# Rescheduling of the ScalarE and VectorE work that forms, splits and stores the half-product left operands of gather chunk 1

A Trainium2 kernel in raw Bass, reviewed for correctness before it was run.

## The reference

~~~python
import numpy as np
import jax
import jax.numpy as jnp
def _softmax(x, axis=-1):
    return jax.nn.softmax(x, axis=axis)
def _gelu(x):
    return jax.nn.gelu(x, approximate=True)
def _silu(x):
    return jax.nn.silu(x)
def _sigmoid(x):
    return jax.nn.sigmoid(x)
def _layernorm(x, axis=-1, eps=1e-05):
    m = jnp.mean(x, axis=axis, keepdims=True)
    v = jnp.var(x, axis=axis, keepdims=True)
    return (x - m) / jnp.sqrt(v + eps)
def _scatter_add(tgt, idx, src, axis=0):
    return tgt.at[idx].add(src)
def _segment_sum(src, seg, n):
    return jax.ops.segment_sum(src, seg, n)
kernel_name = 'mk_gnn_resnorm_d2_gnn_r8_790b30'
def setup_inputs(seed: int=0):
    np.random.seed(seed)
    _w = jnp.asarray
    def _rec_inputs():
        import jax
        import jax.numpy as jnp
        _gk = jax.random.key(seed)
        x = -0.0002117 + 1 * jax.random.normal(jax.random.fold_in(_gk, 1), (1250, 1024), jnp.float32)
        src = jax.random.randint(jax.random.fold_in(_gk, 2), (20000,), 0, 1250, jnp.int32)
        dst = jax.random.randint(jax.random.fold_in(_gk, 3), (20000,), 0, 1250, jnp.int32)
        _o = jnp.argsort(dst, stable=True)
        src = src[_o]
        dst = dst[_o]
        return (x, src, dst)
    x, src, dst = _rec_inputs()
    def _L0_gnn_setup():
        import jax, jax.numpy as jnp
        import numpy as np
        N_NODES = 3125
        N_EDGES = 50000
        D = 1024
        def _sage_layer(h, edge_src, edge_dst, deg_inv, W_self, W_neigh, b):
            msg = h[edge_src]
            agg = jax.ops.segment_sum(msg, edge_dst, num_segments=h.shape[0])
            mean = agg * deg_inv[:, None]
            return h @ W_self + mean @ W_neigh + b
        key = jax.random.key(seed)
        ks = jax.random.split(key, 8)
        s = 1.0 / np.sqrt(D)
        return {'x': jax.random.normal(ks[0], (N_NODES, D), dtype=jnp.float32), 'edge_src': jax.random.randint(ks[1], (N_EDGES,), 0, N_NODES, dtype=jnp.int32), 'edge_dst': jax.random.randint(ks[2], (N_EDGES,), 0, N_NODES, dtype=jnp.int32), 'W_self0': jax.random.normal(ks[3], (D, D), dtype=jnp.float32) * s, 'W_neigh0': jax.random.normal(ks[4], (D, D), dtype=jnp.float32) * s, 'b0': jnp.zeros((D,), dtype=jnp.float32), 'W_self1': jax.random.normal(ks[5], (D, D), dtype=jnp.float32) * s, 'W_neigh1': jax.random.normal(ks[6], (D, D), dtype=jnp.float32) * s, 'b1': jnp.zeros((D,), dtype=jnp.float32)}
    _L0_gnn_all = _L0_gnn_setup()
    _L0_gnn_in = {k: v for k, v in _L0_gnn_all.items() if k in ('W_self0', 'W_neigh0', 'b0', 'W_self1', 'W_neigh1', 'b1')}
    del _L0_gnn_all
    def _L1_gnn_setup():
        import jax, jax.numpy as jnp
        import numpy as np
        N = 2500
        E = 40000
        D_IN = 1024
        D_OUT = 1024
        key = jax.random.key(seed)
        k1, k2, k3, k4 = jax.random.split(key, 4)
        x = jax.random.normal(k1, (N, D_IN), dtype=jnp.float32)
        edge_index = jax.random.randint(k2, (2, E), 0, N, dtype=jnp.int64)
        W = jax.random.normal(k3, (D_OUT, D_IN), dtype=jnp.float32) * (1.0 / np.sqrt(D_IN))
        b = jax.random.normal(k4, (D_OUT,), dtype=jnp.float32) * 0.01
        return {'x': x, 'edge_index': edge_index, 'W': W, 'b': b}
    _L1_gnn_all = _L1_gnn_setup()
    _L1_gnn_in = {k: v for k, v in _L1_gnn_all.items() if k in ('W', 'b')}
    del _L1_gnn_all
    return {'x': x, 'src': src, 'dst': dst, 'L0_gnn_W_self0': _L0_gnn_in['W_self0'], 'L0_gnn_W_neigh0': _L0_gnn_in['W_neigh0'], 'L0_gnn_b0': _L0_gnn_in['b0'], 'L0_gnn_W_self1': _L0_gnn_in['W_self1'], 'L0_gnn_W_neigh1': _L0_gnn_in['W_neigh1'], 'L0_gnn_b1': _L0_gnn_in['b1'], 'L1_gnn_W': _L1_gnn_in['W'], 'L1_gnn_b': _L1_gnn_in['b']}
def reference(x, src, dst, L0_gnn_W_self0, L0_gnn_W_neigh0, L0_gnn_b0, L0_gnn_W_self1, L0_gnn_W_neigh1, L0_gnn_b1, L1_gnn_W, L1_gnn_b):
    import jax
    import jax.numpy as jnp
    def _L0_gnn_ref(x, edge_src, edge_dst, W_self0, W_neigh0, b0, W_self1, W_neigh1, b1):
        import jax, jax.numpy as jnp
        import numpy as np
        N_NODES = 3125
        N_EDGES = 50000
        D = 1024
        def _sage_layer(h, edge_src, edge_dst, deg_inv, W_self, W_neigh, b):
            msg = h[edge_src]
            agg = jax.ops.segment_sum(msg, edge_dst, num_segments=h.shape[0])
            mean = agg * deg_inv[:, None]
            return h @ W_self + mean @ W_neigh + b
        N = x.shape[0]
        deg = jax.ops.segment_sum(jnp.ones_like(edge_dst, dtype=x.dtype), edge_dst, num_segments=N)
        deg_inv = 1.0 / jnp.maximum(deg, 1.0)
        h = jax.nn.relu(_sage_layer(x, edge_src, edge_dst, deg_inv, W_self0, W_neigh0, b0))
        out = _sage_layer(h, edge_src, edge_dst, deg_inv, W_self1, W_neigh1, b1)
        return out
    def _L1_gnn_ref(x, edge_index, W, b):
        import jax, jax.numpy as jnp
        import numpy as np
        N = 2500
        E = 40000
        D_IN = 1024
        D_OUT = 1024
        num_nodes = x.shape[0]
        self_idx = jnp.arange(num_nodes, dtype=edge_index.dtype)
        ei = jnp.concatenate([edge_index, jnp.stack([self_idx, self_idx], axis=0)], axis=1)
        row, col = (ei[0], ei[1])
        h = jnp.einsum('nd,od->no', x, W) + b
        deg = jnp.zeros((num_nodes,), dtype=h.dtype).at[row].add(1.0)
        deg_inv_sqrt = deg ** (-0.5)
        norm = deg_inv_sqrt[row] * deg_inv_sqrt[col]
        msg = norm[:, None] * h[col]
        out = jax.ops.segment_sum(msg, row, num_segments=num_nodes)
        return out
    edge_index = jnp.stack([src, dst])
    x = _layernorm(x + _L0_gnn_ref(x, src, dst, L0_gnn_W_self0, L0_gnn_W_neigh0, L0_gnn_b0, L0_gnn_W_self1, L0_gnn_W_neigh1, L0_gnn_b1), axis=-1)
    x = _layernorm(x + _L1_gnn_ref(x, edge_index, L1_gnn_W, L1_gnn_b), axis=-1)
    return x
_drawn_inputs = setup_inputs
def setup_inputs(seed=0):
    import zlib
    import numpy as np
    out = dict(_drawn_inputs(seed))
    spreads = {'L0_gnn_b0': (0.0, 0.1), 'L0_gnn_b1': (0.0, 0.1)}
    factors = {'L1_gnn_b': 6.73}
    for name, (base, spread) in spreads.items():
        noise = np.random.default_rng([zlib.crc32(name.encode()), seed]).standard_normal(out[name].shape)
        drawn = base * np.exp(spread * noise) if base else spread * noise
        out[name] = jnp.asarray(drawn.astype(out[name].dtype))
    for name, factor in factors.items():
        out[name] = (out[name] * factor).astype(out[name].dtype)
    return out
~~~

## The kernel before

This version passed the check below.

Parts that the change does not touch are left out, as marked.

~~~python
from contextlib import ExitStack
import concourse.bass as bass
from concourse import mybir
P = 128
T = 128
EP = 125
BANK = 512
WINDOW = 48
NO_NODE = 4095
SKIP = 1 << 22
KEY_SHIFT = 2048
EPS = 1e-5
F32 = mybir.dt.float32
F32R = mybir.dt.float32r
I32 = mybir.dt.int32
ACT = mybir.ActivationFunctionType
ALU = mybir.AluOpType
AX_X = mybir.AxisListType.X
def build(nc, x, src, dst, w_self0, w_neigh0, b0, w_self1, w_neigh1, b1, w_gcn, b_gcn, out):
    N, D = x.shape
    E = src.shape[0]
    NT = -(-N // T)
    LAST = N - (NT - 1) * T
    KD = D // P
    EC = E // EP
    GROUPS = NT
    RUN = EC // GROUPS
    HALO = RUN + 2 * WINDOW
    PER = NT * T
    PW = 2 * T
    PANEL = PER * PW
    PSIZE = NT * PW
    CELLS = PER * PER
    PAD_E = E + 2 * WINDOW
    KEY_LOAD, PAIR_KEYS = 1000, 8
    WIDE = 4 * T
    assert D == KD * P and E == EC * EP and EC == GROUPS * RUN and PER * KD == NT * D
    assert N < KEY_SHIFT - 1 and SKIP > CELLS and WIDE == BANK and KD == 8 and NT == 10
    CHUNKS = ((0, 2), (2, 4), (6, 2), (8, 2))
    CHUNKS0 = ((0, 4), (4, 4), (8, 2))
    NEEDS = (3, 7, 9, GROUPS)
    LATE_K = (4, 5, 6, 7, 0, 1, 2, 3)
    BLOCK_ORDER = (6, 4, 5, 7, 0, 1, 2, 3)
    MEAN1_PAIRS = (1, 2, 0, 1, 2, 0, 1, 2, 0, 2)
    SHARED = 5
    N0, S0, GCN = range(3)
    HALF = NT // 2
    KH = KD // 2
    HD = D // 2
    XOP = HALF * KH * 2 * T
    WOP = KH * 2 * HD
    OPS = NT * D
    PRODUCT_BANKS = ((0, 1, 2, 3, 4), (0, 1, 2, 3, 4), (5, 6, 7, 0, 1), (2, 3, 4, 5, 6), (7, 0, 1, 2, 3), (7, 0, 1, 2, 3), (4, 5, 6, 7, 0))
    assert NT == 2 * HALF and KD == 2 * KH and HALF == 5 and XOP + WOP <= OPS and HD == BANK
    with ExitStack() as ctx:
        def sb(name, shape, dt):
            return ctx.enter_context(nc.sbuf_tensor(name, shape, dt))
        def sem(name):
            return ctx.enter_context(nc.semaphore(name))
        def sems(name, n):
            return [sem(f"{name}{i}") for i in range(n)]
        def dram(name, shape, dt=F32):
            return nc.dram_tensor(name, shape, dt, kind="Internal").ap()
# ... lines 64 to 74 left out
        U_AT, WX_AT, R_AT, E_AT, END = (base + n for n in (0, 81920, 163840, 188416, 197120))
# ... lines 76 to 127 left out
        ps = ctx.enter_context(nc.psum_tensor("ps", [P, 8, BANK], F32))
# ... lines 129 to 131 left out
        E_WORDS = GROUPS * HALO
        EDGES_AT, KEYS_AT = 6 * D, 7 * D + BANK
# ... lines 134 to 136 left out
        ZERO_RUN = CELLS // P // 4
# ... lines 138 to 143 left out
        XT_AT = KD * 2 * D
# ... lines 145 to 185 left out
        spare_row = third_hi[:, :]
        halves = [[buf[:, 0:7 * T].rearrange("p (i j) -> p i j", j=T) for buf in bufs]
                  for bufs in ((outb[:, 0, :], outb[:, 1, :]), (raw[:, 0, :], dinv_row[:, :, :].rearrange("p a j -> p (a j)")),
                               (spare_row, bias))]
# ... lines 190 to 206 left out
        GCN_ORDER = (0, 1, 8, 6, 7, 3, 2, 5, 4, 9)
        PAIRS = ((2, 3), (4, 5))
        PLAIN = (0, 1, 8, 6, 7, 9)
        G_ORDER = (0, 4, 1, 5, 2, 6, 3, 7)
        HALF_BANKS = ((1, 0, 5), (3, 2, 4))
        LEFT_PLACE = (0, 1, 5, 2, 6, 3, 4)
# ... lines 213 to 224 left out
        PAIR_BEFORE = (8, 6)
        def xt_turn(t):
            return [i for i in PLAIN if i % 2 == t % 2].index(t) + 1
        def places_free(n):
            if n % 3 == 2:
                return [(left_stored[0], 16 * (4 + 2 * (n // 3)))]
# ... lines 231 to 271 left out
        block_in = sems("block_in", 4)
        left_hi = sem("left_hi")
        left_lo = sem("left_lo")
        left_sum = sem("left_sum")
# ... lines 276 to 283 left out
        stage_in = sems("stage_in", 3)
        stage_sum = sem("stage_sum")
        self_added = sem("self_added")
        u1_hi_done = sem("u1_hi_done")
# ... lines 288 to 329 left out
        yd_lo_done = sem("yd_lo_done")
        g_full = sem("g_full")
        g_hi_done = sem("g_hi_done")
        g_free = sem("g_free")
# ... lines 334 to 346 left out
        H_BLOCKS = [(c, d) for c in range(4) for d in range(KD)]
# ... lines 348 to 355 left out
        def fetch_free(m):
            return m - 3 if m < 2 * KD else 2 * KD - 3 + m % 8 // 2 if m < 3 * KD else m - 7
        def node_cols(chunk):
            return min(chunk[1] * T, N - chunk[0] * T)
        def xk_count(i):
            return 16 * (i // 4 + 1 + max(0, i // 4 - 2 * KD // 4 + 1))
        def lines(chunk):
            t0, n = chunk
            return slice(t0 * T, (t0 + n) * T)
        def node_rows(t):
# ... lines 366 to 376 left out
        def _(sp):
# ... lines 378 to 428 left out
            for k in range(4):
                sp.wait_ge(w_lo_done, KD * S0)
                load_w(S0, k)
            for i, (c, k) in enumerate(S0_STEPS):
                t0, n = CHUNKS0[c]
                if i == 2:
# ... lines 435 to 460 left out
            sp.wait_ge(xt_turned, NT)
            for m, (c, d) in enumerate(H_BLOCKS):
                for i in [S0_BLOCKS.index((b, d)) for b in {0: (0,), 1: (0, 1), 2: (1,), 3: (2,)}[c]]:
                    sp.wait_ge(s0_stored[i % 4], 16 * (i // 4 + 1))
# ... lines 465 to 519 left out
            for c in range(1, 4):
                if c == 3:
                    sp.wait_ge(g_full, KD * 2)
                    sp.wait_ge(s_step, NT * 2)
                load_panels(adj_out, c, m2_panels[c], m2_full)
# ... lines 525 to 537 left out
            def load_left(t, where):
                if xt_turn(t) > 1:
                    sp.wait_ge(xt_full[t % 2], 16 * (xt_turn(t) - 1))
                sp.dma_start(where.bitcast(F32), xt_scr[t, :, :, :]).then_inc(xt_full[t % 2], 16)
            sp.wait_ge(g_full, KD * 3)
            sp.wait_ge(s_step, NT * 3)
            for j in range(4):
# ... lines 545 to 550 left out
            load_w(GCN, 7)
            sp.wait_ge(g_full, KD * 4)
            sp.wait_ge(s_step, NT)
            for s in range(2):
                sp.wait_ge(stored[s], 16 * NT // 2)
            load_rest(0)
            load_rest(1)
            for i, (r, c) in enumerate(((0, 1), (1, 1), (0, 0), (1, 0))):
                sp.dma_start(w_block[i], wt_scr[r * HD:(r + 1) * HD, c * HD:(c + 1) * HD].rearrange("(k p) j -> p k j", p=P)
                             ).then_inc(block_in[i], 16)
# ... lines 561 to 594 left out
        def _(pool):
# ... lines 596 to 598 left out
            nc.gpsimd.affine_select(out=ident[:, :], in_=ident[:, :], compare_op=ALU.not_equal, fill=1.0, base=0,
                                    pattern=[[-1, P]], channel_multiplier=1).then_inc(ident_ready, 1)
            for i, ids in enumerate((dst, src)):
                pool.dma_start(edges_scr[i, WINDOW:WINDOW + E].rearrange("(p c) -> p c", c=EC), ids.rearrange("(p c) -> p c", c=EC)
                               ).then_inc(edges_copied, 16)
# ... lines 604 to 609 left out
            pool.wait_ge(w_hi_done, 2)
            for i, where in enumerate((e_dst, e_src)):
                windows = bass.AP(tensor=edges_scr.tensor, offset=i * PAD_E, ap=[[RUN, EP], [RUN * EP, GROUPS], [1, HALO]])
                pool.dma_start(where[0:EP, :, :], windows).then_inc(edges_in, 16)
            def clear(table, done):
                runs = table.rearrange("(p a j) o -> a p (j o)", a=4, j=ZERO_RUN)
                for a in range(4):
                    pool.dma_start(runs[a, :, :], zeros).then_inc(done, 16)
            pool.wait_ge(pool_set, 3)
            pool.wait_ge(w_hi_done, KD)
            clear(adj_in, cleared_in)
            def put(table, index, counts, j, done):
                pool.indirect_dma_start(
                    table, bass.IndirectOffsetOnAxis(ap=index[0:EP, j:j + 1], axis=0), counts[0:EP, j:j + 1], None,
                    bounds_check=CELLS - 1, oob_is_err=False).then_inc(done, 16)
            pool.wait_ge(ones_ready, 4)
            pool.wait_ge(flag_ready, 1)
# ... lines 627 to 663 left out
        def _(act):
# ... lines 665 to 674 left out
            def split_hi(l, k):
# ... lines 676 to 680 left out
                elif l == GCN and k == 5:
                    act.wait_ge(g_full, 2 * KD)
                    act.wait_ge(s_step, 2 * NT)
                elif l == GCN:
                    act.wait_ge(g_full, 32)
                    act.wait_ge(s_step, 4 * NT)
                nc.scalar.activation(w_row(l, k, 0), raw_slots[raw_slot[l, k]], ACT.Copy).then_inc(w_hi_done, 1)
# ... lines 688 to 718 left out
            act.wait_ge(b0c_ready, 1)
            for i, (c, d) in enumerate(S0_BLOCKS):
                act.wait_ge(s0_full, i + 1)
                if i == 0:
# ... lines 723 to 735 left out
            def left_high(i):
# ... lines 737 to 744 left out
                elif i == 6:
                    act.wait_ge(h_done, KD * 4)
                    act.wait_ge(pad_zero, 1)
                nc.scalar.activation(left_op[i % 2][:, :, :, 0, :], lefts[i], ACT.Copy).then_inc(left_hi, 1)
            def right_high(n):
                g, i = n // 7, n % 7
# ... lines 751 to 767 left out
            def evict_11(g, p):
                act.wait_ge(product, HALF * (7 * g + 1) + p + 1)
                nc.scalar.activation(result[g][:, p, 0:HD], ps[:, product_bank(g, 0, p), :], ACT.Copy).then_inc(bank_copied, 1)
            for m, (c, d) in enumerate(H_BLOCKS):
                act.wait_ge(h_sum, m + 1)
                t0 = CHUNKS[c][0]
# ... lines 774 to 784 left out
                for p in range(HALF):
                    if i == 0:
                        keep_first(g, p)
                    elif i == 1:
                        evict_11(g, p)
                    if p == 0 and n + 1 < 14:
                        right_high(n + 1)
                if n == 12:
                    for t0 in (0, HALF):
                        u1_high(0, t0)
            for t0 in (0, HALF):
                u1_high(1, t0)
            def root(t, n):
                act.wait_ge(mv_done, n + 1)
                nc.scalar.activation(std[:, t % 2:t % 2 + 1], mv[:, t % 2, 1:2], ACT.Sqrt, bias=eps[:, 0:1]).then_inc(std_done, 1)
            for t in range(NT):
                root(t, t)
                act.wait_ge(norm_done, t + 1)
                act.dma_start(y_scr[node_rows(t), :], outb[0:rows(t), t % 2, :]).then_inc(stored[t % 2], 16)
                if t == 0:
                    act.wait_ge(u1_lo_done, 4)
                nc.scalar.activation(yd_of(t)[:, 0, :], outb[:, t % 2, :], ACT.Copy, scale=dscale[:, t:t + 1]).then_inc(yd_hi_done, 1)
                if 1 <= t <= KD:
                    k = t - 1
                    act.wait_ge(wt_turned, k + 1)
                    nc.scalar.activation(late[:, k % 2, :], pair_bank(3), ACT.Copy).then_inc(wt_copied, 1)
                    act.wait_ge(wt_copied, k + 1)
                    act.dma_start(wt_scr.rearrange("(k p) o -> p k o", p=P)[:, :, k * P:(k + 1) * P],
                                  late[:, k % 2, :].rearrange("p (k o) -> p k o", k=KD)).then_inc(wt_stored[k % 2], 16)
            def store_g(m):
                c, d = H_BLOCKS[m]
                t0, n = CHUNKS[c]
                act.wait_ge(g_hi_done, (m if c == 0 else m - KD) + 1)
                act.wait_ge(g_free, m + 1)
                act.dma_start(xt_scr[t0:t0 + n, :, d, :].rearrange("t p j -> p t j"), g_out[m % 4][:, 0:n, :, :].rearrange("p n h j -> p n (h j)")
                              ).then_inc(g_stored[m % 4], 16)
            def store_halves(n):
                c, i, pair = units[n]
                act.wait_ge(left_lo, 8 + n)
                for h in range(2):
                    act.dma_start(halves_scr[pair, :, :, i, h * T:(h + 1) * T].rearrange("i p j -> p i j"), halves[n % 3][h]
                                  ).then_inc(left_stored[0] if n % 3 == 2 else g_stored[2 * (n % 3) + h], 16)
            units = [(1, i, pair) for i in range(KH) for pair in range(2)]
            for m, (c, d) in enumerate(H_BLOCKS):
                n = CHUNKS[c][1]
                if c != 1:
                    act.wait_ge(g_full, m + 1)
                    if m == 0:
                        act.wait_ge(acc_free, acc_index("MEAN1", NT - 1) + 1)
                        for s in range(2):
                            act.wait_ge(stored[s], 16 * NT // 2)
                    if d >= 4 or c > 0:
                        act.wait_ge(g_stored[m % 4], 16 * ((0, None, 5, 7)[c] + d // 4))
                    nc.scalar.activation(g_out[m % 4][:, 0:n, 0, :].bitcast(F32R), by_tile(ps[:, g_bank(m), 0:n * T]), ACT.Copy
                                         ).then_inc(g_hi_done, 1)
                    if (c, d) == (2, 0):
                        store_halves(7)
                    elif m >= 1:
                        store_g(m - 1)
                elif d % 2 == 1:
                    for n in [v for v, (chunk, i, _) in enumerate(units) if chunk == c and i == d // 2]:
                        hi, lo = halves[n % 3]
                        col = units[n][2] * 2 * T
                        if n == 2:
                            act.wait_ge(stage_sum, NT)
                        for free in places_free(n):
                            act.wait_ge(*free)
                        act.wait_ge(g_full, m + 1)
                        nc.scalar.activation(lo[:, 5, :], ps[:, g_bank(m - 1), col:col + T], ACT.Copy)
                        nc.scalar.activation(lo[:, 6, :], ps[:, g_bank(m), col + T:col + 2 * T], ACT.Copy).then_inc(left_hi, 1)
                        act.wait_ge(left_sum, 5 + n)
                        nc.scalar.activation(hi[:, :, :].bitcast(F32R), lo[:, :, :], ACT.Copy).then_inc(left_hi, 1)
                        if n == 0:
                            store_g(KD - 1)
                        else:
                            store_halves(n - 1)
                if m in (4, 9, 13, 16, 20, 24):
                    split_hi(GCN, (4, 9, 13, 16, 20, 24).index(m))
            store_g(31)
            split_hi(GCN, 6)
            split_hi(GCN, 7)
            def sum_high(x):
                act.wait_ge(right_sum, 9 + x)
                nc.scalar.activation(sums_of_w[x][:, :, 0, :], sums_whole[x][:, :, 1, :], ACT.Copy).then_inc(right_hi, 1)
            def keep_half(q, i):
                bank, product_of, where = ((HALF_BANKS[q][0], 0, kept_5), (HALF_BANKS[q][1], 1, kept_2), (HALF_BANKS[q][2], 3, kept_1))[i]
                act.wait_ge(product, half_product(7 * q + product_of))
                if q == 0 and i == 0:
                    act.wait_ge(g_stored[3], 16 * 9)
                    act.wait_ge(scol_full, 4)
                elif i == 0:
                    act.wait_ge(combined, half_read(q - 1, 3))
                nc.scalar.activation(where, ps[:, bank, :], ACT.Copy).then_inc(bank_copied, 1)
            def store_out(t):
                act.wait_ge(norm_done, position(t) + 1)
                act.dma_start(out[node_rows(t), :], outb[0:rows(t), t % 2, :]).then_inc(stored[t % 2], 16)
            for t, sums in ((0, (0, 1)), (1, (2,)), (8, (3, 4)), (6, ())):
                root(t, position(t))
                store_out(t)
                for x in sums:
                    sum_high(x)
            for q in range(2):
                before = ((7,), (3, 2))[q]
                root(before[0], position(before[0]))
                keep_half(q, 0)
                store_out(before[0])
                keep_half(q, 1)
                if q > 0:
                    root(before[1], position(before[1]))
                    store_out(before[1])
                keep_half(q, 2)
            for t in (5, 4):
                root(t, position(t))
                store_out(t)
            t = NT - 1
            root(t, position(t))
            for n in range(2):
                cols = slice(n * BANK, (n + 1) * BANK)
                act.wait_ge(norm_done, position(t) + 1 + n)
                act.dma_start(out[node_rows(t), cols], outb[0:rows(t), t % 2, cols]).then_inc(stored[t % 2], 16)
        @block.vector
        def _(dve):
            steps = [0]
            own = slice(WINDOW, WINDOW + RUN)
            def then_next(ins):
                steps[0] += 1
                ins.then_inc(prep, 1)
                dve.wait_ge(prep, steps[0])
            def once(out, a, b, op):
                return nc.vector.scalar_tensor_tensor(out, a, 1.0, b, ALU.mult, op)
            def grouped(buf):
# ... lines 916 to 970 left out
            def repeats(g):
                STEPS = 9
# ... lines 973 to 975 left out
                mine = key[0:EP, g, own].unsqueeze(2).broadcast_to([EP, RUN, WINDOW])
                for k, (first, found) in enumerate(((0, before), (WINDOW + 1, behind))):
                    near = key[0:EP, g, first:first + RUN]
                    near = bass.AP(tensor=near.tensor, offset=near.offset, ap=[*near.ap, [1, WINDOW]])
# ... lines 980 to 993 left out
            def evict_lo(q, t):
                dve.wait_ge(u_hi_done, t + 1)
                nc.vector.tensor_tensor(u[:, :, t, 1, :], pair_bank(acc_pair(q, t)).rearrange("p (a j) -> p a j", a=2),
                                        u[:, :, t, 0, :].bitcast(F32), ALU.subtract).then_inc(acc_free, 1)
            def newton(root, value, spare, step, done):
                dve.wait_ge(step, done)
                nc.vector.tensor_tensor(spare, root, root, ALU.mult).then_inc(step, 1)
                dve.wait_ge(step, done + 1)
                nc.vector.tensor_tensor(spare, spare, value, ALU.mult).then_inc(step, 1)
                dve.wait_ge(step, done + 2)
                nc.vector.tensor_scalar(spare, spare, -0.5, 1.5, ALU.mult, ALU.add).then_inc(step, 1)
                dve.wait_ge(step, done + 3)
                nc.vector.tensor_tensor(root, root, spare, ALU.mult).then_inc(step, 1)
                dve.wait_ge(step, done + 4)
            def half_stats(s, n, of=None):
                z = outb[:, s, :] if of is None else of
# ... lines 1010 to 1063 left out
            def left_low(i):
                dve.wait_ge(left_hi, i + 1)
                nc.vector.tensor_tensor(left_op[i % 2][:, :, :, 1, :], lefts[i], left_op[i % 2][:, :, :, 0, :].bitcast(F32), ALU.subtract
                                        ).then_inc(left_lo, 1)
# ... lines 1068 to 1133 left out
            def stage_bias(t):
                dve.wait_ge(stage_in[t % 3], 16 * (t // 3 + 1))
                if t == 0:
                    dve.wait_ge(bias_full, 16)
                once(stage[t % 3], stage[t % 3], bias[:, :], ALU.add).then_inc(stage_sum, 1)
            def add_self(t):
                dve.wait_ge(stage_sum, t + 1)
                if t < HALF:
                    dve.wait_ge(*summed(1, 3, t))
# ... lines 1143 to 1146 left out
            def u1_low(half, t0):
                dve.wait_ge(u1_hi_done, 2 * half + t0 // HALF + 1)
                once(u[:, half, t0:t0 + HALF, 1, :], u1[:, t0:t0 + HALF, half * HD:(half + 1) * HD],
                     u[:, half, t0:t0 + HALF, 0, :].bitcast(F32), ALU.subtract).then_inc(u1_lo_done, 1)
            for m, (c, d) in enumerate(H_BLOCKS):
                t0, n = CHUNKS[c]
                width = node_cols(CHUNKS[c])
# ... lines 1154 to 1170 left out
                if 1 <= d <= n // 2:
                    done = t0 // 2 + d
                    nc.vector.tensor_reduce(dpart[:, :], m1_panels[c][:, :, d - 1, :].bitcast(F32), AX_X, ALU.add).then_inc(dsum_part, 1)
                    dve.wait_ge(dsum_part, done)
                    nc.vector.tensor_tensor(dsum[:, :], dsum[:, :], dpart[:, :], ALU.add).then_inc(dsum_done, 1)
                    dve.wait_ge(dsum_done, done)
                    if done == NT // 2:
                        nc.vector.tensor_scalar(dsum[:, :], dsum[:, :], 1.0, None, ALU.add).then_inc(dscale_step, 1)
                if d == 5:
# ... lines 1180 to 1223 left out
                        stage_bias(0)
                    elif (n, p) in ((9, 2), (9, 3)):
                        stage_bias(p - 1)
                    elif n == 10 and p >= 2:
                        add_self(p - 2)
                    elif n == 11 and p in (1, 2):
                        stage_bias(p + 2)
                        add_self(p + 2)
                    elif n == 11 and p == 3:
                        stage_bias(5)
                    elif n == 12 and p in (1, 2, 3):
                        if p > 1:
                            stage_bias(p + 4)
                        add_self(p + 4)
            for t0 in (0, HALF):
                u1_low(1, t0)
            for t in range(NT):
                s = t % 2
                z = outb[:, s, :]
                dve.wait_ge(acc_full, acc_index("MEAN1", t) + 1)
                if t >= 2:
                    dve.wait_ge(stored[s], 16 * (t // 2))
                else:
                    dve.wait_ge(right_lo, 14)
                if t < HALF:
                    dve.wait_ge(*summed(1, 5, t))
                else:
                    dve.wait_ge(*summed(1, 6, t - HALF))
                nc.vector.scalar_tensor_tensor(z, pair_bank(acc_pair("MEAN1", t))[:, :], dinv[:, t:t + 1], s1[:, t, :],
                                               ALU.mult, ALU.add).then_inc(acc_free, 1)
                dve.wait_ge(acc_free, acc_index("MEAN1", t) + 1)
                for n in range(2):
                    half_stats(s, n)
                norm(t, t, D)
                yd_lo, yd_hi = yd_of(t)[:, 1, :], yd_of(t)[:, 0, :]
                dve.wait_ge(yd_hi_done, t + 1)
                nc.vector.scalar_tensor_tensor(yd_lo, z, dscale[:, t:t + 1], yd_hi.bitcast(F32), ALU.mult, ALU.subtract
                                               ).then_inc(yd_lo_done, 1)
            def scale_step(c, k):
                t0, n = CHUNKS[c]
                total = sacc[:, 0:n * T].rearrange("p (n j) -> p n j", j=PW)
                panels = m2_panels[c][:, k, :, :].bitcast(F32)
                if k == 0:
                    dve.wait_ge(m2_full[c], 16 * n // 2)
                    if c >= 1:
                        dve.wait_ge(scol_full, c)
                    nc.vector.tensor_scalar(total, panels, dscale[:, 0:1], None, ALU.mult).then_inc(s_step, 1)
                else:
                    dve.wait_ge(s_step, NT * c + k)
                    nc.vector.scalar_tensor_tensor(total, panels, dscale[:, k:k + 1], total, ALU.mult, ALU.add).then_inc(s_step, 1)
            def scale_done(c):
                t0, n = CHUNKS[c]
                dve.wait_ge(scol_full, c + 1)
                nc.vector.tensor_tensor(sfac[:, t0:t0 + n], ps[:, 4, t0:t0 + n], dscale[:, t0:t0 + n], ALU.mult
                                        ).then_inc(sfac_done, 1)
            def halve(n, m, pair, final):
                a, b = (ps[:, g_bank(i), pair * 2 * T:(pair + 1) * 2 * T] for i in (m - 1, m))
                hi, lo = halves[n % 3]
                for free in places_free(n):
                    dve.wait_ge(*free)
                a1, a2, b1, b2 = lo[:, 5, :], a[:, T:2 * T], b[:, 0:T], lo[:, 6, :]
                dve.wait_ge(left_hi, 8 + 2 * n)
                nc.vector.tensor_tensor(lo[:, 1, :], a2, b2, ALU.add)
                with_a = nc.vector.tensor_tensor(lo[:, 3, :], a2, a1, ALU.subtract)
                nc.vector.tensor_tensor(lo[:, 0, :], b1, a1, ALU.add)
                with_b = nc.vector.tensor_tensor(lo[:, 4, :], b1, b2, ALU.subtract)
                if final:
                    with_a.then_inc(g_free, 1)
                    with_b.then_inc(g_free, 1)
                once(lo[:, 2, :], a1, b2, ALU.add).then_inc(left_sum, 1)
                dve.wait_ge(left_hi, 9 + 2 * n)
                once(lo[:, :, :].bitcast(F32R), lo[:, :, :], hi[:, :, :], ALU.subtract).then_inc(left_lo, 1)
            done = 0
            for m, (c, d) in enumerate(H_BLOCKS):
                n = CHUNKS[c][1]
                if m == 0:
                    for s in range(2):
                        dve.wait_ge(stored[s], 16 * NT // 2)
                if c != 1:
                    dve.wait_ge(g_hi_done, (m if c == 0 else m - KD) + 1)
                    nc.vector.tensor_tensor(g_out[m % 4][:, 0:n, 1, :].bitcast(F32R), by_tile(ps[:, g_bank(m), 0:n * T]),
                                            g_out[m % 4][:, 0:n, 0, :], ALU.subtract).then_inc(g_free, 1)
                    for k in {0: (0, 1), 1: (2, 3), 2: (4, 5), 3: (6, 7), 4: (8, 9)}.get(d, ()):
                        scale_step(c, k)
                else:
                    if d == 0:
                        for k in range(4):
                            scale_step(c, k)
                    if d % 2 == 1:
                        dve.wait_ge(g_full, m + 1)
                        for pair in range(n // 2):
                            halve(done, m, pair, pair == n // 2 - 1)
                            done += 1
                        for k in {1: (4, 5, 6), 3: (7, 8, 9)}.get(d, ()):
                            scale_step(c, k)
                if d == 7:
                    scale_done(c)
                if m in (4, 9, 13, 16, 20, 24):
                    split_lo(GCN, (4, 9, 13, 16, 20, 24).index(m))
            split_lo(GCN, 6)
            split_lo(GCN, 7)
            after = [0]
            def then_after(ins):
                after[0] += 1
                ins.then_inc(r_done, 1)
                dve.wait_ge(r_done, after[0])
            def add_rest(t):
                if t == 0:
                    dve.wait_ge(bias_full, 32)
                    dve.wait_ge(sfac_done, 4)
                dve.wait_ge(res_full[t % 2], 16 * (turn_of(t) + 1))
                then_after(nc.vector.scalar_tensor_tensor(rest_of(t), bias[:, :], sfac[:, t:t + 1], rest_of(t), ALU.mult, ALU.add))
            def outb_free(t):
                if turn_of(t) == 0:
                    for j in range(4):
                        dve.wait_ge(g_stored[j], 16 * 9)
                else:
                    dve.wait_ge(stored[t % 2], 16 * (NT // 2 + turn_of(t)))
            def plain(t):
                outb_free(t)
                dve.wait_ge(acc_full, acc_index(GCN, t) + 1)
                nc.vector.scalar_tensor_tensor(outb[:, t % 2, :], pair_bank(acc_pair(GCN, t))[:, :], dscale[:, t:t + 1], rest_of(t),
                                               ALU.mult, ALU.add).then_inc(acc_free, 1)
                dve.wait_ge(acc_free, acc_index(GCN, t) + 1)
                for n in range(2):
                    half_stats(t % 2, n)
            def weight_sum(x):
                i, j, op = ((0, 1, ALU.subtract), (2, 1, ALU.add), (3, 2, ALU.subtract), (2, 0, ALU.add), (3, 1, ALU.add))[x]
                dve.wait_ge(block_in[i], 48)
                dve.wait_ge(block_in[j], 48)
                once(sums_whole[x][:, :, 1, :], w_block[i], w_block[j], op).then_inc(right_sum, 1)
            def sum_low(x):
                dve.wait_ge(right_hi, 15 + x)
                once(sums_of_w[x][:, :, 1, :], sums_whole[x][:, :, 1, :], sums_of_w[x][:, :, 0, :].bitcast(F32), ALU.subtract
                     ).then_inc(right_lo, 1)
            def pair_sums(q):
                t1, t2 = PAIRS[q]
                low, high = slice(0, HD), slice(HD, D)
                c, d, a = (ps[:, bank, :] for bank in HALF_BANKS[q])
                def scaled(t, cols, bank, i):
                    nc.vector.scalar_tensor_tensor(rest_of(t)[:, cols], bank, dscale[:, t:t + 1], rest_of(t)[:, cols], ALU.mult, ALU.add
                                                   ).then_inc(combined, 1)
                    dve.wait_ge(combined, half_read(q, i))
                dve.wait_ge(product, half_product(7 * q + 2))
                scaled(t1, high, c, 0)
                dve.wait_ge(bank_copied, half_copied(q, 2))
                then_after(once(kept_2, kept_5, kept_2, ALU.add))
                then_after(once(kept_1, kept_1, kept_2, ALU.subtract))
# ... lines 1372 to 1431 left out
        def _(pe):
# ... lines 1433 to 1461 left out
            def linear(q, t):
# ... lines 1463 to 1473 left out
                if q == GCN and t == NT - 1:
                    for n in range(2):
                        cols = slice(n * BANK, (n + 1) * BANK)
                        for i, (k, left, right) in enumerate(steps):
                            ins = nc.tensor.matmul(acc[:, cols], left_tile[:, k, left * T:(left + 1) * T], w_row(q, k, right)[:, cols],
                                                   start=(i == 0), stop=(i == len(steps) - 1))
                        ins.then_inc(half_full, 1)
                    return
                for i, (k, left, right) in enumerate(steps):
                    if q == N0 and t < NT - 1 and i == 4:
                        turn_tile(t + 1)
# ... lines 1485 to 1499 left out
            def first_two():
# ... lines 1501 to 1507 left out
                seen = set()
                for i, (t, k, left, right) in enumerate(shared + own[0] + own[1]):
                    if i == 5:
                        turn_tile(1)
# ... lines 1512 to 1524 left out
            def self_turned():
                for i, (c, k) in enumerate(S0_STEPS):
                    n = CHUNKS0[c][1]
                    width = node_cols(CHUNKS0[c])
                    first, final = i % KD == 0, i % KD == KD - 1
                    pe.wait_ge(xk_full[i % 4], xk_count(i))
                    slot = xs_flat[:, i % 4 * 2 * BANK:i % 4 * 2 * BANK + n * 2 * T]
# ... lines 1532 to 1537 left out
                    if c == 0:
                        pe.wait_ge(w_lo_done, KD * S0 + k + 1)
                    for j, d in enumerate(BLOCK_ORDER):
                        if first and c > 0:
                            pe.wait_ge(s0_free, KD * (c - 1) + j + 1)
                        elif first and d < 4:
                            pe.wait_ge(acc_free, acc_index(N0, 8 + d // 2) + 1)
                        for left, right in ((0, 0), (0, 1), (1, 0)):
                            ins = nc.tensor.matmul(block_of[d], w[:, k, left, d * P:(d + 1) * P], where[right],
                                                   start=(first and left + right == 0), stop=(final and left == 1))
                        if final:
                            ins.then_inc(s0_full, 1)
                        elif j == KD - 1:
# ... lines 1551 to 1553 left out
            def mean0(exact):
                for c, (t0, n) in enumerate(CHUNKS):
                    width = node_cols((t0, n))
                    panels = m1_panels[c][:, :, :, 0:width // (n // 2)]
# ... lines 1558 to 1614 left out
            def products(g):
                for i in range(7):
                    n = 7 * g + i
                    if g == 0:
                        pe.wait_ge(left_hi, i + 1)
                        pe.wait_ge(left_lo, i + 1)
                    else:
# ... lines 1622 to 1652 left out
            def gather(exact):
                for c, (t0, n) in enumerate(CHUNKS):
                    width = node_cols((t0, n))
                    panels = m2_panels[c][:, :, :, 0:width // (n // 2)]
                    pe.wait_ge(m2_full[c], 16 * n // 2)
                    def block_step(at, k):
# ... lines 1659 to 1664 left out
                        if k == NT - 1:
                            ins.then_inc(g_full, 1)
                    if c == 0:
                        pe.wait_ge(acc_free, acc_index("MEAN1", 8) + 1)
# ... lines 1669 to 1685 left out
            def half_products(q):
                right = [(KH, HD), (0, 0), 0, 1, 2, 3, 4]
                for i in range(7):
# ... lines 1689 to 1707 left out
                    for k in range(KH):
                        for l, r in ((0, 0), (0, 1), (1, 0)):
                            if i < 2:
                                row, col = right[i]
                                moving = w_row(GCN, row + k, r)[:, col:col + HD]
                            else:
                                moving = sums_of_w[right[i]][:, k, r, :]
# ... lines 1715 to 1753 left out
_INS = ["x", "src", "dst", "L0_gnn_W_self0", "L0_gnn_W_neigh0", "L0_gnn_b0", "L0_gnn_W_self1", "L0_gnn_W_neigh1", "L0_gnn_b1",
        "L1_gnn_W", "L1_gnn_b"]
def kernel(**inputs):
# ... lines 1757 to 1762 left out
    for name in _INS:
        a = _np.ascontiguousarray(inputs[name])
        arrays[f"in_{name}"] = a
        args.append(nc.dram_tensor(f"in_{name}", a.shape, _mybir.dt.from_np(a.dtype), kind="ExternalInput").ap())
    shape = inputs["x"].shape
    args.append(nc.dram_tensor("out", shape, _mybir.dt.float32, kind="ExternalOutput").ap())
# ... lines 1769 to 1772 left out
~~~

## The change

For the four-tile chunk of the second gather, each odd `d` yields two units. Each unit is two PSUM slices copied by ScalarE, five combinations formed by VectorE, a high part, a low part and two stores. The old order took one unit through its copies, sums and high part before the next unit's copies, so the two engines waited on each other in turn. The new order handles both units of a `d` together: all copies, then all sums, then all high parts, low parts and stores. This should shorten the exchange and release the gather's PSUM banks earlier, with the `left_hi` thresholds renumbered and VectorE's own `places_free` waits dropped.

~~~diff
--- before.py
+++ after.py
@@ -836,29 +836,29 @@
                     if d >= 4 or c > 0:
                         act.wait_ge(g_stored[m % 4], 16 * ((0, None, 5, 7)[c] + d // 4))
                     nc.scalar.activation(g_out[m % 4][:, 0:n, 0, :].bitcast(F32R), by_tile(ps[:, g_bank(m), 0:n * T]), ACT.Copy
                                          ).then_inc(g_hi_done, 1)
-                    if (c, d) == (2, 0):
-                        store_halves(7)
-                    elif m >= 1:
+                    if m >= 1 and (c, d) != (2, 0):
                         store_g(m - 1)
                 elif d % 2 == 1:
-                    for n in [v for v, (chunk, i, _) in enumerate(units) if chunk == c and i == d // 2]:
-                        hi, lo = halves[n % 3]
-                        col = units[n][2] * 2 * T
-                        if n == 2:
-                            act.wait_ge(stage_sum, NT)
+                    two = (d - 1, d)
+                    act.wait_ge(g_full, m + 1)
+                    if d == 1:
+                        act.wait_ge(stage_sum, NT)
+                    for n in two:
+                        lo, col = halves[n % 3][1], units[n][2] * 2 * T
                         for free in places_free(n):
                             act.wait_ge(*free)
-                        act.wait_ge(g_full, m + 1)
                         nc.scalar.activation(lo[:, 5, :], ps[:, g_bank(m - 1), col:col + T], ACT.Copy)
                         nc.scalar.activation(lo[:, 6, :], ps[:, g_bank(m), col + T:col + 2 * T], ACT.Copy).then_inc(left_hi, 1)
+                        if n == 0:
+                            store_g(KD - 1)
+                    for n in two:
+                        hi, lo = halves[n % 3]
                         act.wait_ge(left_sum, 5 + n)
                         nc.scalar.activation(hi[:, :, :].bitcast(F32R), lo[:, :, :], ACT.Copy).then_inc(left_hi, 1)
-                        if n == 0:
-                            store_g(KD - 1)
-                        else:
-                            store_halves(n - 1)
+                    for n in two:
+                        store_halves(n)
                 if m in (4, 9, 13, 16, 20, 24):
                     split_hi(GCN, (4, 9, 13, 16, 20, 24).index(m))
             store_g(31)
             split_hi(GCN, 6)
@@ -1275,26 +1275,25 @@
                 t0, n = CHUNKS[c]
                 dve.wait_ge(scol_full, c + 1)
                 nc.vector.tensor_tensor(sfac[:, t0:t0 + n], ps[:, 4, t0:t0 + n], dscale[:, t0:t0 + n], ALU.mult
                                         ).then_inc(sfac_done, 1)
-            def halve(n, m, pair, final):
+            def halve(n, m, pair):
                 a, b = (ps[:, g_bank(i), pair * 2 * T:(pair + 1) * 2 * T] for i in (m - 1, m))
-                hi, lo = halves[n % 3]
-                for free in places_free(n):
-                    dve.wait_ge(*free)
+                lo = halves[n % 3][1]
                 a1, a2, b1, b2 = lo[:, 5, :], a[:, T:2 * T], b[:, 0:T], lo[:, 6, :]
-                dve.wait_ge(left_hi, 8 + 2 * n)
+                dve.wait_ge(left_hi, 8 + n // 2 * 4 + n % 2)
                 nc.vector.tensor_tensor(lo[:, 1, :], a2, b2, ALU.add)
                 with_a = nc.vector.tensor_tensor(lo[:, 3, :], a2, a1, ALU.subtract)
                 nc.vector.tensor_tensor(lo[:, 0, :], b1, a1, ALU.add)
                 with_b = nc.vector.tensor_tensor(lo[:, 4, :], b1, b2, ALU.subtract)
-                if final:
+                if pair == 1:
                     with_a.then_inc(g_free, 1)
                     with_b.then_inc(g_free, 1)
                 once(lo[:, 2, :], a1, b2, ALU.add).then_inc(left_sum, 1)
-                dve.wait_ge(left_hi, 9 + 2 * n)
+            def halve_low(n):
+                hi, lo = halves[n % 3]
+                dve.wait_ge(left_hi, 10 + n // 2 * 4 + n % 2)
                 once(lo[:, :, :].bitcast(F32R), lo[:, :, :], hi[:, :, :], ALU.subtract).then_inc(left_lo, 1)
-            done = 0
             for m, (c, d) in enumerate(H_BLOCKS):
                 n = CHUNKS[c][1]
                 if m == 0:
                     for s in range(2):
@@ -1310,11 +1309,12 @@
                         for k in range(4):
                             scale_step(c, k)
                     if d % 2 == 1:
                         dve.wait_ge(g_full, m + 1)
-                        for pair in range(n // 2):
-                            halve(done, m, pair, pair == n // 2 - 1)
-                            done += 1
+                        for pair in range(2):
+                            halve(d - 1 + pair, m, pair)
+                        for pair in range(2):
+                            halve_low(d - 1 + pair)
                         for k in {1: (4, 5, 6), 3: (7, 8, 9)}.get(d, ()):
                             scale_step(c, k)
                 if d == 7:
                     scale_done(c)
~~~

## The check

The check is the build for the chip, then a run in the instruction-level simulator with its race detector on. The run must end, and the outputs must be finite and agree with the reference within bounds. The ways it can end:

A. it passes
B. a data race: two accesses to the same memory (SBUF, PSUM or DRAM) that nothing orders, a PSUM bank conflict among them
C. a semaphore race: a wait that different increments can meet, or an increment or clear that is not ordered with a wait and can change what the wait sees
D. deadlock or hang: instructions wait on each other for ever, whether the build finds the cycle, the simulator stops, or the run times out
E. NaN or inf turns up in an output or on the way
F. wrong values: finite, but they differ from the reference by more than the check allows
G. a read of memory that was never written or still holds another tile's data, or an access out of bounds
H. the build refuses the kernel: no space, an operand or instruction that the hardware rules do not allow, or a check of the builder such as low-precision accumulation
I. the chip stops the program with an error

## The review, before the run

**`left_hi` counts.** The seven `left_high` calls leave it at 7. Each odd `d` adds four: copies of the even unit, copies of the odd unit, high of the even, high of the odd. Unit 0 needs 8 and unit 1 needs 9; their highs are 10 and 11. Unit 2 needs 12 and unit 3 needs 13. `8 + n // 2 * 4 + n % 2` and `10 + n // 2 * 4 + n % 2` give exactly these. Only ScalarE increments it.

**`left_sum`, `left_lo`, `g_free`.** VectorE runs `halve` for both units, then `halve_low` for both. `left_sum` therefore reaches 5+n and `left_lo` 8+n in unit order, as `act.wait_ge(left_sum, 5 + n)` and `store_halves` expect. `g_free` still rises by two per odd `d`, in pair 1. By then VectorE's pair 0 reads precede it in program order, and ScalarE's copies of both pairs precede `left_hi`. The release to TensorE is safe.

**Deadlock.** `store_g(KD - 1)` still comes before `places_free(1)`, which by the store side's semaphores depends on `g_stored[3]`. It needs only block 7's `g_hi_done` and `g_free`. Each unit reuses its place three units later, so its previous store was issued in an earlier group: 3 after 0, 5 after 2, 6 after 3, 7 after 4. `left_stored[0]` for unit 5 is 16·6, reached after the two stores of unit 2. The `stage_sum` wait moves to `d == 1`, long after that work ended. No cycle found.

**SBUF places.** VectorE no longer waits on `places_free`. ScalarE waits on it before the copies that raise `left_hi`, so the order carries through. The ordinary `g_out` path already relies on this: after `m == 0`, VectorE waits only on `g_hi_done`. The low subtraction follows the high copy, and the stores follow `left_lo`. Unit 7 is not stored twice or skipped: `store_halves(7)` now ends the `d == 7` group, and `(2, 0)` issues no store. The `g_stored` totals remain 5, 7 and 9 at the later waits.

**Shapes, numerics, indices.** `two = (d - 1, d)` matches the list `units`. Operands, dtypes and arithmetic are unchanged, and all seven slices are written before `hi` reads them.

**PSUM banks: the least trusted place.** Both pairs of a `d` lie in the same two banks, `g_bank(m - 1)` and `g_bank(m)`, at columns 0:256 and 256:512, on all partitions.

In the old order ScalarE waited for `left_sum` 5+n before starting the next unit. VectorE's PSUM reads of pair 0 were then over, and VectorE's reads of pair 1 waited for ScalarE's copies. The banks were used by one engine at a time.

In the new order ScalarE raises `left_hi` after pair 0 and continues in the first loop to pair 1's `nc.scalar.activation(lo[:, 5, :], ps[:, g_bank(m - 1), col:col + T], ACT.Copy)`. The same increment lets VectorE begin `nc.vector.tensor_tensor(lo[:, 1, :], a2, b2, ALU.add)`, where `a2` is in `g_bank(m - 1)`. The wait on `left_sum` now stands only in the second loop. Nothing orders ScalarE's pair 1 reads against VectorE's pair 0 reads of the same bank.

At `d == 1` the wait for block 7's store may separate them in time, but it does not order them. At `d == 3`, for example, with `left_hi` at 12, VectorE reads unit 2 while ScalarE copies unit 3. Both engines will often have been waiting on the same `g_full`, so real overlap is likely.

The Trainium skill's page "PSUM — Partial Sum Buffer" says two engines in one bank and quadrant collide even when both only read, and at disjoint columns. The remaining doubt is whether the detector reports a pair of reads. If it does not, nothing else here fails.

Chances: A 0.34, B 0.58, C 0.02, D 0.02, E 0.005, F 0.015, G 0.01, H 0.005, I 0.005.

Forecast: B

## The result

The version failed with a data race.

~~~text
PsumBankConflict: PSUM bank conflict (core 0): Activation READ(ps) and the earlier DVE READ(ps) both use PSUM bank 2, partitions 0-31, and nothing orders them: the earlier instruction is DVE instruction #524 and engine Activation is only synchronized with DVE instructions through #517. Two engines may not access one 2048-byte PSUM bank within the same 32-partition quadrant at the same time, reads included and whether or not their bytes overlap (here partitions 0-127 on DVE and 0-127 on Activation): the bank is one single-ported RAM per partition and the hardware does not arbitrate. On trn2 the NEFF runs to completion and NRT reports TRAINIUM_NC_ERROR_TYPE_PSUM_COLLISION (NRT_EXEC_COMPLETED_WITH_ERR, code 1004), a colliding read can return corrupted data and a colliding Activation or DVE write is mostly dropped; measured for every pairing of a PE write, an Activation read or write and a DVE read or write in one block, clean across quadrants and across banks. Order the two with a semaphore wait, or put them on different banks. (neuron-cc's scheduler fences such pairs, in a pass concourse does not run; Tile serializes the accesses to each PSUM bank.)
Prior Instruction I-5072 : DVE TensorTensor out=[dt.float32@outb_59_set+1408:[[2048, 128], [1, 128]]] in=[dt.float32@ps_set+1152:[[4096, 128], [1, 128]], dt.float32@outb_59_set+1664:[[2048, 128], [1, 128]]] op=AluOpType.subtract 
Current Instruction I-3608 : ACT Activation wait:S[g_stored3]>=32 out=[dt.float32@dinv_row_set+640:[[1024, 128], [1, 128]]] in=[dt.float32@ps_set+1280:[[4096, 128], [1, 128]], 0, 1, 0] func=ActivationFunctionType.Copy 
~~~

## The repair

A later version passed the same check. Against the failing version:

~~~diff
--- before.py
+++ after.py
@@ -1274,19 +1274,19 @@
             def scale_done(c):
                 t0, n = CHUNKS[c]
                 dve.wait_ge(scol_full, c + 1)
                 nc.vector.tensor_tensor(sfac[:, t0:t0 + n], ps[:, 4, t0:t0 + n], dscale[:, t0:t0 + n], ALU.mult
                                         ).then_inc(sfac_done, 1)
             def halve(n, m, pair):
                 a, b = (ps[:, g_bank(i), pair * 2 * T:(pair + 1) * 2 * T] for i in (m - 1, m))
                 lo = halves[n % 3][1]
                 a1, a2, b1, b2 = lo[:, 5, :], a[:, T:2 * T], b[:, 0:T], lo[:, 6, :]
-                dve.wait_ge(left_hi, 8 + n // 2 * 4 + n % 2)
+                dve.wait_ge(left_hi, 9 + n // 2 * 4)
                 nc.vector.tensor_tensor(lo[:, 1, :], a2, b2, ALU.add)
                 with_a = nc.vector.tensor_tensor(lo[:, 3, :], a2, a1, ALU.subtract)
                 nc.vector.tensor_tensor(lo[:, 0, :], b1, a1, ALU.add)
                 with_b = nc.vector.tensor_tensor(lo[:, 4, :], b1, b2, ALU.subtract)
                 if pair == 1:
                     with_a.then_inc(g_free, 1)
                     with_b.then_inc(g_free, 1)
                 once(lo[:, 2, :], a1, b2, ALU.add).then_inc(left_sum, 1)
             def halve_low(n):
~~~

## Why

**The two instructions.** The Activation read has output `dinv_row_set+640`. `dinv_row` is the `lo` buffer of units with `n % 3 == 1`, and 640 is 5·128, so this is a `lo[:, 5, :]` copy. Its input `ps_set+1280` is bank 2 (which starts at 1024) at column 256, so `col` is 256 and the unit is odd.

Of units 1, 4 and 7, unit 4 is even. The wait `g_stored3>=32` fits unit 1: only blocks 3 and 7 have raised `g_stored[3]` by then, and units 1 and 4 add to it before unit 7.

The DVE instruction writes `outb_59_set+1408`, which is 1024 + 3·128, so it is `lo[:, 3, :]` of a unit with `n % 3 == 0`. It reads bank 2 at column 128, which is `a2` of pair 0, and it subtracts. It is `with_a` of an even unit. Unit 6 would need `left_hi` 20, so this is unit 0. Both instructions belong to `d == 1`, m = 9.

**What went unordered.** ScalarE copies unit 0's two slices and raises `left_hi` to 8. VectorE waited for `8 + n // 2 * 4 + n % 2`, which is 8, and begins reading `a2` from bank 2.

ScalarE meanwhile stays in its first loop. It runs `store_g(KD - 1)` and `places_free(1)`, then reads bank 2 again for unit 1. Its only wait on VectorE's sums, `act.wait_ge(left_sum, 5 + n)`, now stands in the second loop, after all the copies. In the old order that wait came before the next unit's copies and kept the engines apart.

**The numbers in the message.** ScalarE's last ordering with VectorE is `act.wait_ge(g_free, m + 1)` inside `store_g(7)`, raised by block 7's subtraction. If that is #517 and waits are not numbered, then:
- `scale_done(0)` is #518;
- four `scale_step` calls at m = 8 are #519 to #522;
- `lo[:, 1, :]` is #523;
- `lo[:, 3, :]` is #524.

This matches "synchronized with DVE instructions through #517" and "DVE instruction #524". `lo[:, 1, :]` reads the same bank and is equally unordered. The `b1` reads against the `lo[:, 6, :]` copy in `g_bank(m)` have the same gap. So has every later odd `d`, because the code is the same. None of these was reported by the run.

**The repair.** One line changes: `dve.wait_ge(left_hi, 9 + n // 2 * 4)`. Units 0 and 1 now both wait for 9, and units 2 and 3 for 13. Those values are reached only when ScalarE has finished the copies of both units of that `d`.

ScalarE's next work after the copies is the high parts, which touch only SBUF and wait for `left_sum`. VectorE therefore has the two banks without ScalarE during its sums.

This is a real ordering between the two engines, so it cures the conflict. It costs the overlap of VectorE's first sums with ScalarE's second copies. It adds no cycle, because ScalarE reaches 9 before its first `left_sum` wait of the group.

**Lines not at fault.** The dropped `places_free` waits in VectorE, the `left_hi` numbering of the highs in `halve_low`, the `pair == 1` test for `g_free` and the moved stores all stay in the passing version. The run does not show how closely the two reads fell in time.

## On a chip

It would do harm wherever the two reads overlap in time: the PSUM page of the Trainium skill measured ScalarE reading against VectorE reading in one bank and quadrant as an error in which the readers mostly get wrong data. At `d == 1` the wait for block 7's store may keep them apart in practice. At later odd `d` the code offers less to separate them, but how they would fall on a chip was not run.

## The review in hindsight

The forecast was right, and so was the cause. The deciding step was to ask what still separates ScalarE's second copies from VectorE's first reads once `left_sum` "now stands only in the second loop". The review compared that with the old order, where the same wait stood between the two units.

It named the very ScalarE instruction that the tool reported. It also noted that the wait at `d == 1` "may separate them in time, but it does not order them", and the report came from exactly that place. It quoted the `lo[:, 1, :]` add as VectorE's side, while the message names the `lo[:, 3, :]` subtract. Both read `a2` under the same wait.

One flaw is the weight left on passing, because of doubt whether the detector reports a pair of reads. The check names a PSUM bank conflict among the races, and the skill page it cited lists that pairing among the measured collisions, so the doubt deserved less.

## What to carry to other kernels

When work of two engines is regrouped from one unit at a time to several, list the PSUM banks each engine reads or writes in the new order and find the wait that separates them, pure reads included. Columns do not matter: two engines at different columns of one bank and quadrant can still collide. A semaphore that says a unit's data is ready does not say the producer has left the bank, so check, for each later access of the producer to that bank, that the consumer waits for it or that it waits for the consumer. A wait that only delays one engine, such as one for an unrelated store, does not order it.
